# A change to a kernel

A Trainium2 kernel in raw Bass. Each change is traced through the code before it is run; then its result is given, and at the end why.

## The inputs

From the reference program:

~~~python
kernel_name = 'mk_gnn_resnorm_d4_gnn_r8_47b7a5'
~~~

The reference program's inputs, by name, type and shape:

~~~text
x: float32 [12500, 64]
src: int32 [412500]
dst: int32 [412500]
edge_attr_32: float32 [412500, 32]
edge_type_64: int32 [412500]
edge_weight1: float32 [412500, 1]
L0_gnn_basis: float32 [64, 64, 64]
L0_gnn_comp: float32 [64, 64]
L0_gnn_bias: float32 [64]
L0_gnn_res_w: float32 [64, 64]
L0_gnn_res_b: float32 [64]
L0_gnn_gamma: float32 [64]
L0_gnn_beta: float32 [64]
L1_gnn_W1: float32 [64, 128]
L1_gnn_b1: float32 [128]
L1_gnn_W2: float32 [128, 64]
L1_gnn_b2: float32 [64]
L2_gnn_mW1: float32 [160, 128]
L2_gnn_mb1: float32 [128]
L2_gnn_mW2: float32 [128, 64]
L2_gnn_mb2: float32 [64]
L2_gnn_uW1: float32 [128, 128]
L2_gnn_ub1: float32 [128]
L2_gnn_uW2: float32 [128, 64]
L2_gnn_ub2: float32 [64]
~~~

## The kernel

This version passes the check below. Parts that the changes do not touch are left out, as marked.

~~~python
import numpy as np
import concourse.bass as bass
from concourse import mybir
from contextlib import ExitStack
F32 = mybir.dt.float32
I32 = mybir.dt.int32
BF16 = mybir.dt.bfloat16
ALU = mybir.AluOpType
ACT = mybir.ActivationFunctionType
AX = mybir.AxisListType
N = 12500
E = 412500
P = 128
NT = 98
NP = NT * P
LAST = N - (NT - 1) * P
K = 24
KB = 26
EB = K * P
NB = 135
NR = 64
NQ = K // 4
ACCW = NP + P
NPAD = NB * EB - E
# ... lines 25 to 42 stand in the diff
        def sb(name, shape, dt=F32):
            return ctx.enter_context(nc.sbuf_tensor(name, shape, dt))
        def dram(name, shape, dt=F32):
            return nc.dram_tensor(name, shape, dt).ap()
        Yd = dram("Yd", (NP, NR * 64))
        Td = dram("Td", (NP, 64))
        Ud = dram("Ud", (NP, 64))
# ... lines 50 to 68 stand in the diff
        acc = sb("acc", [P, ACCW])
        vb = sb("vb", [P, 10 * 128])
        wA = sb("wA", [P, 256])
        wB = sb("wB", [P, 512])
        wC = sb("wC", [P, 512])
# ... lines 74 to 81 stand in the diff
        x3 = X[:, :].rearrange("p (t f) -> p t f", f=64)
        z65 = Z[:, :].rearrange("p (t f) -> p t f", f=65)
        z3 = z65[:, :, 0:64]
        B3 = [big[:, NT * 64 * q:NT * 64 * (q + 1)].rearrange("p (t f) -> p t f", f=64) for q in range(2)]
        def bc_f(v, t=NT, f=64):
            return v.unsqueeze(2).to_broadcast([P, t, f])
        def bc_t(v, t, f):
            return v.unsqueeze(1).to_broadcast([P, t, f])
        stored = ctx.enter_context(nc.semaphore("stored"))
        DENSE = {}
        def phase(names, body):
# ... lines 93 to 99 left out
            DENSE.update({n: ctx.enter_context(nc.semaphore(n)) for n in names if n not in DENSE})
# ... lines 101 to 103 left out
        GENERAL = ["sa", "sb", "st", "sv", "su", "sn", "sz", "sl", "sq", "sr", "sx", "sw", "sk"]
        def edge_phase(names, body, *swdge):
# ... lines 106 to 125 stand in the diff
            return v if type(v) is int else e.snap(v)
        def chain(eng, sem):
            n = [0]
            def link(ins):
                n[0] += 1
                ins.then_inc(sem, 1)
                eng.wait_ge(sem, n[0])
# ... lines 133 to 136 left out
        def ytab(sm, block, s):
            def loc(name, shape, dt=F32):
                return s.enter_context(nc.sbuf_tensor(name, shape, dt))
# ... lines 140 to 143 left out
            xB = [loc(f"xB{q}", [P, 4 * P], BF16) for q in range(2)]
            R = [loc(f"R{q}", [P, 4096], BF16) for q in range(3)]
# ... lines 146 to 159 stand in the diff
                return PS[c][:, :].rearrange("p (o r) -> p r o", r=64)
# ... lines 161 to 167 left out
            def _(e):
                def load(g):
                    t0, n = GRP[g]
                    if g >= 2:
                        e.wait_ge(sm["sp"], 7 * (g - 1))
                    for h in (LO, HI):
                        e.dma_start(xt[g % 2][h, 0:n * P], xT[:, t0 * P:(t0 + n) * P]).then_inc(sm[f"x{g % 2}"], 16)
                for q in range(4):
# ... lines 176 to 189 stand in the diff
                    store(e, t)
# ... lines 191 to 193 left out
            def _(e):
                link = chain(e, sm["sp"])
# ... lines 196 to 204 stand in the diff
                           lambda: nc.gpsimd.tensor_scalar(lo_, lo_, -0.5, None, ALU.is_lt),
                           lambda: nc.gpsimd.tensor_scalar(hi_, hi_, -0.5, None, ALU.is_lt),
# ... lines 207 to 263 left out
            def _(e):
                nc.vector.memset(ones[:, :], 1.0)
                for c in range(9):
                    if c < 8:
                        e.wait_ge(sm["w0"], c + 1)
                        nc.vector.tensor_tensor(Wt[c], wps(c), R3[0][:, :, 8 * c:8 * c + 8],
                                                ALU.subtract).then_inc(sm["w1"], 1)
                    if c:
                        o = slice(8 * c - 8, 8 * c)
                        e.wait_ge(sm["w2"], c)
                        nc.vector.tensor_tensor(Wt[c - 1][LO], Wt[c - 1][LO], R3[1][LO, :, o],
                                                ALU.subtract).then_inc(sm["w3"], 1)
                nc.vector.tensor_copy(R[2][HI, :], R[0][HI, :]).then_inc(sm["ws"], 1)
# ... lines 277 to 286 stand in the diff
                evac(e, 0, "cv", nc.vector.tensor_copy, range(8, NT - 8))
                e.wait_ge(sm["fl"], 13)
# ... lines 289 to 295 stand in the diff
                loads = [(vec(i), l0v[i:i + 1, :].to_broadcast([P, 64])) for i in range(4)]
                loads += [(vec(V_B1, 128), l1b1.to_broadcast([P, 128])), (vec(V_B2), l1b2.to_broadcast([P, 64])),
# ... lines 298 to 301 left out
                for c in range(10):
                    if c < 8:
                        e.wait_ge(sm["we"], c + 1)
                        nc.scalar.activation(R3[0][:, :, 8 * c:8 * c + 8], wps(c), ACT.Copy).then_inc(sm["w0"], 1)
                    if 1 <= c < 9:
                        e.wait_ge(sm["w1"], c)
                        nc.scalar.activation(R3[1][:, :, 8 * c - 8:8 * c], Wt[c - 1], ACT.Copy).then_inc(sm["w2"], 1)
                    if c >= 2:
                        e.wait_ge(sm["w3"], c - 1)
                        nc.scalar.activation(R3[2][LO, :, 8 * c - 16:8 * c - 8], Wt[c - 2][LO], ACT.Copy).then_inc(sm["ws"], 1)
                evac(e, 1, "ca", lambda d, sr: nc.scalar.activation(d, sr, ACT.Copy), range(NT))
                e.wait_ge(sm["v"], 16 * len(loads))
        phase(["wq0", "wq1", "wq2", "wq3", "wc", "we", "l", "go", "v", "sl", "w0", "w1", "w2", "w3", "ws", "x0", "x1", "sp", "d", "fl", "fc", "fm", "m", "cv", "ca", "y0", "y1", "y2", "y3"], ytab)
        def typed_pass(sm, block, s):
# ... lines 316 to 417 stand in the diff
                        e.wait_ge(sm["mul"], b)
                    if not last:
                        prep(b + 1, 1 - j, 16 * (i + 1 + j), reg(e, b + 2))
                    e.wait_ge(sm["cm0"], c1)
# ... lines 422 to 480 stand in the diff
            def body(sm, block, s):
                wz = big[:, 0:NT * 96].bitcast(BF16).rearrange("p (t f) -> p t f", f=192)
                HB = HD + P - D
                b0 = NT * 96 + HB // 2
                buf = [big[:, NT * 96:b0].bitcast(BF16),
# ... lines 486 to 493 stand in the diff
                pa = [PS[j][:, 0:192] for j in range(2)]
                pt = [PS[2 + j][0:64, 0:D] for j in range(2)]
                def load(e, h, b, j, i):
                    u = 2 * j + h
# ... lines 498 to 504 stand in the diff
                            if c < PC_N:
                                nc.scalar.activation(wz[:, PC[c], 0:64], z3[:, PC[c], :], ACT.Copy).then_inc(sm["s1"], 1)
                            if c:
                                e.wait_ge(sm["s2"], c)
# ... lines 509 to 515 stand in the diff
                    for u in range(3):
                        nc.vector.memset(buf[u][:, HD:HB], 0.0).then_inc(sm["zf"], 1)
                    for c in range(PC_N + 1):
                        if c < PC_N:
# ... lines 520 to 522 left out
                            nc.vector.tensor_tensor(rest[c % 2], z3[:, PC[c], :], wz[:, PC[c], 0:64],
                                                    ALU.subtract).then_inc(sm["s2"], 1)
                        if c:
                            e.wait_ge(sm["s3"], c)
                            nc.vector.tensor_tensor(wz[:, PC[c - 1], 128:192], rest[(c - 1) % 2], wz[:, PC[c - 1], 64:128],
                                                    ALU.subtract).then_inc(sm["s5"], 1)
                    e.wait_ge(sm["s2"], PC_N)
# ... lines 530 to 536 stand in the diff
                        nc.vector.tensor_tensor(dst, dst, pt[j], ALU.add).then_inc(sm["ct"], 1)
                    def turn(b, j, i):
# ... lines 539 to 545 left out
                        nc.vector.tensor_copy(t, pa[j][0:D, 0:64]).then_inc(sm["ce"], 1)
                        for q in (1, 2):
                            e.wait_ge(sm["ce"], 8 * b + (17 + q))
                            nc.vector.tensor_tensor(t, t, pa[j][0:D, 64 * q:64 * q + 64], ALU.add).then_inc(sm["ce"], 1)
                        for q in (0, 1):
                            e.wait_ge(sm["ce"], 8 * b + (20 + 2 * q))
                            nc.vector.tensor_copy(p[:, 64 * q:64 * q + 64], t).then_inc(sm["ce"], 1)
# ... lines 553 to 560 stand in the diff
                    e.wait_ge(sm["zf"], 3)
                    def place(b, j):
                        e.wait_ge(sm["ce"], 8 * b + 24)
                        e.wait_ge(sm["ct"], b + 1)
                        for q in range(3):
                            last = nc.tensor.matmul(pt[j], tp[j][0:D, 64 * q:64 * q + 64], sel[j][0:D, :],
                                                    start=(q == 0), stop=(q == 2))
                        last.then_inc(sm["tr"], 1)
                    def turn(b, j, i):
                        e.wait_ge(sm["ce"], 8 * b + 4)
                        for h in range(2):
                            e.wait_ge(sm[f"w{2 * j + h}"], 16 * i + 16)
                            for c in range(NT // 2):
                                t = NT // 2 * h + c
                                if type(b) is int and t % PT == 0:
                                    e.wait_ge(sm["s5"], t // PT + 1)
                                last = nc.tensor.matmul(pa[j], buf[2 * j + h][:, D * c:D * c + P], wz[:, t, :],
                                                        start=(t == 0), stop=(t == NT - 1))
# ... lines 579 to 586 stand in the diff
# ... lines 587 to 599 left out
        def general(sm, table, typed, wide, stores=0):
            F = P if wide else 65 if typed else 64
# ... lines 602 to 609 left out
            def chunks(e, f):
# ... lines 611 to 677 left out
            def vector(e):
# ... lines 679 to 687 left out
                    def link(ins):
                        n[0] += 1
                        ins.then_inc(sm["sr"], 1)
                        e.wait_ge(sm["sr"], c * L + n[0])
# ... lines 692 to 699 left out
                    nc.vector.tensor_copy(dB, dF.to_broadcast([P, P])).then_inc(sm["sb"], 1)
# ... lines 701 to 721 left out
                def g(t):
                    e.wait_ge(sm["st"], t + (NB * K + 1))
                    dst = acc[0:F, bass.ds(t * P, P)]
# ... lines 725 to 727 left out
        PT = 14
        NPC = NT // PT
        PC = [slice(p * PT, (p + 1) * PT) for p in range(NPC)]
        def ln_vector(e, link, sm, src, d, sq, pre=None):
# ... lines 732 to 751 left out
        def dense0(sm, block, s):
# ... lines 753 to 764 left out
            def at(p):
                return -(-PT * (p + 1) // 4) - 1
# ... lines 767 to 895 left out
        def dense1(sm, block, s):
# ... lines 897 to 917 left out
            def _(e):
                e.wait_ge(sm["w"], 48)
                def first(g):
# ... lines 921 to 1077 left out
        def wide(sm, block, s):
# ... lines 1079 to 1082 left out
            gv = [G[j][:, 0:K * P].rearrange("p (k n) -> p k n", n=P) for j in range(2)]
# ... lines 1084 to 1094 left out
            def sync(e):
                for j in range(2):
# ... lines 1097 to 1103 stand in the diff
                def turn(b, j, i):
                    if type(b) is not int or b + 2 < NB:
                        e.wait_ge(sm["x2"], reg(e, b + 2))
                        load(b + 2, j)
# ... lines 1108 to 1114 stand in the diff
                e.wait_ge(sm["dq"], 16 * NB)
            def gpsimd(e):
                def turn(b, j, i):
                    if not at(b, 0):
                        e.wait_ge(sm["x2"], reg(e, b))
                    e.wait_ge(sm[f"m{j}"], 16 * i + 16)
                    e.sem_inc(sm["pool"], 1)
                    for k in range(KL if at(b, NB - 1) else K):
# ... lines 1123 to 1129 stand in the diff
                def prep(j, loaded, n, row):
# ... lines 1131 to 1133 left out
                    nc.vector.tensor_tensor(rel[j][:, 0:K], mt[j][:, 2 * K:3 * K],
                                            mt[j][:, 3 * K:3 * K + 1].to_broadcast([P, K]), ALU.subtract).then_inc(sm["rel"], 1)
# ... lines 1136 to 1156 left out
                def add(b, n):
                    at = e.value_load(basei[0:1, bass.ds(b, 1)], min_val=0, max_val=N)
                    e.wait_ge(sm["tr"], n)
                    dst = acc[:, bass.ds(at, P)]
                    nc.vector.tensor_tensor(dst, dst, turned, ALU.add).then_inc(sm["acc"], 1)
                def turn(b, j, i):
                    first, last, b = at(b, 0), at(b, NB - 1), reg(e, b)
# ... lines 1164 to 1182 left out
                    low(1, n)
# ... lines 1184 to 1190 stand in the diff
                def load(b, j):
                    for h in range(2):
                        at = e.value_load(halfi[0:1, bass.ds(2 * b + h, 1)], min_val=0, max_val=N)
                        e.dma_start(qw[j][h][0:HR, :], Qd[bass.ds(at, HR), :]).then_inc(sm[f"f{j}"], 16)
# ... lines 1195 to 1200 left out
                def turn(b, j, i):
                    n = reg(e, b + 1)
                    high(0, n)
                    if at(b, NB - 1):
                        middle(0, n)
                        return
                    high(1, n)
                    middle(0, n)
                    high(2, reg(e, b + 2))
                    middle(1, n)
                    middle(2, n)
                    if type(b) is not int or b + 2 < NB:
# ... lines 1213 to 1219 stand in the diff
                        k = C * q + c
# ... lines 1221 to 1234 left out
                def turn(b, j, i):
                    first, last, b = at(b, 0), at(b, NB - 1), reg(e, b)
                    nxt = 1 if at(b, NB - 2) else 0 if last else ST
                    n = reg(e, b + 1)
                    if not first:
                        turned_sum(b)
                    for q in range(1 if last else ST):
                        e.wait_ge(sm[f"o{q}"], n)
                        agg(j, q, KL if last else K)
                        if q == 0 and nxt:
                            e.wait_ge(sm[f"f{1 - j}"], 48 * (i + j) + 48)
                        if q < nxt:
                            pre(1 - j, q)
                e.wait_ge(sm["w"], 64)
                e.wait_ge(sm["f0"], 48)
# ... lines 1250 to 1256 stand in the diff
        def dense2(sm, block, s):
# ... lines 1258 to 1266 left out
            def at(p):
                return -(-PT * (p + 1) // 4) + 2
# ... lines 1269 to 1277 left out
            def _(e):
                e.wait_ge(sm["w"], 64)
                def first(g):
# ... lines 1281 to 1327 left out
            def _(e):
                link = chain(e, sm["d"])
                def one(g):
# ... lines 1331 to 1335 left out
                    nc.vector.tensor_tensor(c[:, 0:n, 64:128], c[:, 0:n, 64:128], r, ALU.add).then_inc(sm["c1"], 1)
# ... lines 1337 to 1369 left out
            def _(e):
# ... lines 1371 to 1393 left out
# ... lines 1394 to 1400 stand in the diff
        phase(["w", "zw", "o", "p", "q", "t", "h", "z", "c", "a"], dense1)
        edge_phase(["w0", "w1", "w2", "w3", "fr", "s1", "s2", "s3", "s5", "zf", "ce", "ct", "tr"], conv(Ud, 1, 16 * (NPC + 13)))
        phase(["w", "zq", "oz", "ep", "eq", "o0", "o1", "o2", "pe", "ev", "xt", "xc", "pp", "d", "v", "r", "ld", "lq",
               "xb", "tv"], dense1b)
        edge_phase(["m0", "m1", "f0", "f1", "dq", "w", "io", "ot", "oh", "rel", "pool", "ag", "tr", "sm", "acc"] + [
# ... lines 1406 to 1413 stand in the diff
    import concourse.bacc as _bacc
    from concourse.bass_utils import run_bass_kernel_spmd as _run
# ... lines 1416 to 1421 stand in the diff
    ef[:E] = g["edge_attr_32"]
# ... lines 1423 to 1445 stand in the diff
        "compT": g["L0_gnn_comp"].T,
        "l0v": np.stack([g["L0_gnn_bias"], g["L0_gnn_res_b"], g["L0_gnn_gamma"], g["L0_gnn_beta"]]),
# ... lines 1448 to 1472 left out
~~~

## The check

Each version is built for the chip and then run in the instruction-level simulator with its race detector on. The run must end, and the outputs must be finite and agree with the reference within bounds. A version can fail by a data race, a semaphore race, a deadlock, NaN or inf, wrong values, a read of memory that it has not written, or a refusal by the build. The simulator fills memory that was never written with NaN and refuses most reads of bytes that still belong to an earlier tile.

## Change 1, to the kernel above

~~~diff
--- before.py
+++ after.py
@@ -25,18 +25,25 @@
 KL = -(-E // P) - (NB - 1) * K
 FAR = 1 << 20
 NCH = NB * K
-MW = 5 * K + 1
+MW = 4 * K + 1
+KA = 25
+NA = -(-E // (P * KA))
+LA = -(-E // P) - (NA - 1) * KA
+NPA = NA * KA * P - E
+NCA = NA * KA
+MA = 5 * KA + 1
 W = 5
-D = K * W
+D = KA * W
 HD = NT // 2 * D
 GN = 4
-GC = K // GN
-TR = K // 3
-RS = GC * ((W + 1) * NT + P)
+GC = KA // GN
+GM = KA - (GN - 1) * GC
+TR = -(-KA // 3)
+RS = GM * ((W + 1) * NT + P)
 PC_N = 7
 GRP = [(g * 4, min(4, NT - g * 4)) for g in range((NT + 3) // 4)]
 EPS = 1e-5
-def build(nc, x, xT, meta, dstp, d0, d0s, jrow, half, dstr, wgt, efT, base, ident, iota, basis, compT, l0v, res_wT,
+def build(nc, x, xT, meta, metaA, dstp, d0, d0s, jrow, half, dstr, wgt, efT, base, basa, ident, iota, basis, compT, l0v, res_wT,
           W1, l1b1, W2, l1b2, mW1, mb1, mW2, mb2, uW1, ub1, uW2, ub2, out):
     ctx = ExitStack()
     with ctx:
@@ -50,19 +57,20 @@
         Pd = dram("Pd", (NP, P))
         Qd = dram("Qd", (NP + P, P))
         Ad = dram("Ad", (NP + P, P))
-        Aj = [dram(f"Aj{j}", (NB // 2 + 1, P, 2 * HD), BF16) for j in range(2)]
+        Aj = [dram(f"Aj{j}", (NA // 2 + 1, P, 2 * HD), BF16) for j in range(2)]
         idt = sb("idt", [P, P])
         io = sb("io", [P, P])
         ones = sb("ones", [P, P])
         basei = sb("basei", [P, NB + 1], I32)
-        basef = sb("basef", [P, NB + 1])
+        basea = sb("basea", [P, NA + 1], I32)
+        basef = sb("basef", [P, NA + 1])
         X = sb("X", [P, NT * 64])
         Z = sb("Z", [P, NT * 65])
         deg = sb("deg", [P, NT])
         flagi = sb("flagi", [1, 1], I32)
         pcol = sb("pcol", [P, 1])
         halfi = sb("halfi", [1, 2 * NB + 4], I32)
-        slot = sb("slot", [P, NB])
+        slot = sb("slot", [P, NA])
         dinv = sb("dinv", [P, NT])
         st1 = sb("st1", [P, NT])
         st2 = sb("st2", [P, NT])
@@ -74,8 +82,8 @@
         big = sb("big", [P, 4 * KB * P])
         G = [big[:, j * KB * P:(j + 1) * KB * P] for j in range(2)]
         OH = [big[:, (j + 2) * KB * P:(j + 3) * KB * P] for j in range(2)]
-        mt = [sb(f"mt{j}", [P, MW], I32) for j in range(2)]
-        ix = [sb(f"ix{j}", [P, K], I32) for j in range(2)]
+        mt = [sb(f"mt{j}", [P, MA], I32) for j in range(2)]
+        ix = [sb(f"ix{j}", [P, KA], I32) for j in range(2)]
         rel = [sb(f"rel{j}", [P, K]) for j in range(2)]
         PT_ = ctx.enter_context(nc.psum_tensor("ps", [P, 4096], F32))
         PS = [PT_[:, 512 * i:512 * (i + 1)] for i in range(8)]
@@ -106,20 +114,20 @@
             own = {n: ctx.enter_context(nc.semaphore(f"p{len(used)}_{n}")) for n in ("sg", "sh", "sc") + swdge}
             used.append(own)
             phase(GENERAL + names, lambda sm, block, s: body(sm | own, block, s))
-        def blocks(e, turn, between=None):
+        def blocks(e, turn, count, between=None):
             turn(0, 0, 0)
             if between:
                 between()
-            with e.Fori(0, NB // 2, 1) as i:
+            with e.Fori(0, count // 2, 1) as i:
                 turn(2 * i + 1, 1, i)
                 turn(2 * i + 2, 0, i + 1)
-        def short_blocks(e, turn):
+        def short_blocks(e, turn, count):
             turn(0, 0, 0)
-            with e.Fori(0, NB // 2 - 1, 1) as i:
+            with e.Fori(0, count // 2 - 1, 1) as i:
                 turn(2 * i + 1, 1, i)
                 turn(2 * i + 2, 0, i + 1)
-            turn(NB - 2, 1, NB // 2 - 1)
-            turn(NB - 1, 0, NB // 2)
+            turn(count - 2, 1, count // 2 - 1)
+            turn(count - 1, 0, count // 2)
         def at(b, n):
             return type(b) is int and b == n
         def reg(e, v):
@@ -146,14 +154,14 @@
             st = [OH[0], G[0], OH[1], G[1]]
             Wt = [big[:, 8192 + c * 512:8704 + c * 512].rearrange("p (r o) -> p r o", o=8) for c in range(8)]
             R3 = [R[q][:, :].rearrange("p (r o) -> p r o", o=64) for q in range(3)]
-            da, di = acc[:, 0:NCH], acc[:, NCH:2 * NCH].bitcast(I32)
-            lo_, hi_ = acc[:, NCH:2 * NCH], acc[:, 2 * NCH:3 * NCH]
-            d0i, df = acc[:, 2 * NCH:3 * NCH + 1].bitcast(I32), Z[:, 0:NCH + 1]
+            da, di = acc[:, 0:NCA], acc[:, NCA:2 * NCA].bitcast(I32)
+            lo_, hi_ = acc[:, NCA:2 * NCA], acc[:, 2 * NCA:3 * NCA]
+            d0i, df = acc[:, 2 * NCA:3 * NCA + 1].bitcast(I32), Z[:, 0:NCA + 1]
             cnt = st1[:, 0:1]
             bas = big[0:64, 0:8192].rearrange("b (o i) -> b o i", i=P)
             cT = wA[0:64, 0:64]
-            sl, sj = wB[0:D, 0:2 * NB].bitcast(I32), wB[0:D, 2 * NB:2 * NB + 1]
-            sa, sb_ = wC[0:D, 0:NB], wC[0:D, NB:2 * NB]
+            sl, sj = wB[0:D, 0:2 * NA].bitcast(I32), wB[0:D, 2 * NA:2 * NA + 1]
+            sa, sb_ = wC[0:D, 0:NA], wC[0:D, NA:2 * NA]
             H = 2048
             LO, HI = slice(0, 64), slice(64, P)
             def wps(c):
@@ -176,14 +184,15 @@
                     e.dma_start(big[0:64, 2048 * q:2048 * (q + 1)], basis[:, 2048 * q:2048 * (q + 1)]).then_inc(sm[f"wq{q}"], 16)
                 load(0)
                 load(1)
-                loads = [(pcol[:, :], iota[0:1, :].rearrange("a b -> b a")), (basei[:, :], base.to_broadcast([P, NB + 1])),
+                loads = [(pcol[:, :], iota[0:1, :].rearrange("a b -> b a")), (basea[:, :], basa.to_broadcast([P, NA + 1])),
+                         (basei[:, :], base.to_broadcast([P, NB + 1])),
                          (sl, d0s), (sj, jrow), (io[:, :], iota), (idt[:, :], ident), (halfi[:, :], half), (X[:, :], x)]
                 for d, sr in loads:
                     e.dma_start(d, sr).then_inc(sm["l"], 16)
                 e.wait_ge(sm["l"], 16 * len(loads))
                 e.sem_inc(sm["go"], 1)
                 e.dma_start(di, dstp).then_inc(sm["d"], 16)
-                e.dma_start(d0i, d0.to_broadcast([P, NCH + 1])).then_inc(sm["d"], 16)
+                e.dma_start(d0i, d0.to_broadcast([P, NCA + 1])).then_inc(sm["d"], 16)
                 for t in range(NT):
                     if t % 4 == 2 and t // 4 + 2 < len(GRP):
                         load(t // 4 + 2)
@@ -196,9 +205,9 @@
                 flags = chain(e, sm["fl"])
                 outside = (lambda: nc.gpsimd.tensor_copy(da, di),
                            lambda: nc.gpsimd.tensor_copy(df, d0i),
-                           lambda: nc.gpsimd.tensor_tensor(lo_, da, df[:, 0:NCH], ALU.subtract),
-                           lambda: nc.gpsimd.tensor_tensor(hi_, df[:, 1:NCH + 1], da, ALU.subtract),
-                           lambda: nc.gpsimd.tensor_tensor(da, df[:, 1:NCH + 1], df[:, 0:NCH], ALU.subtract),
+                           lambda: nc.gpsimd.tensor_tensor(lo_, da, df[:, 0:NCA], ALU.subtract),
+                           lambda: nc.gpsimd.tensor_tensor(hi_, df[:, 1:NCA + 1], da, ALU.subtract),
+                           lambda: nc.gpsimd.tensor_tensor(da, df[:, 1:NCA + 1], df[:, 0:NCA], ALU.subtract),
                            lambda: nc.gpsimd.tensor_scalar(da, da, (W + 1) / 2, None, ALU.subtract),
                            lambda: nc.gpsimd.tensor_tensor(da, da, da, ALU.mult),
                            lambda: nc.gpsimd.tensor_scalar(da, da, (W / 2) ** 2, None, ALU.is_gt),
@@ -277,10 +286,10 @@
                 evac(e, 0, "cv", nc.vector.tensor_copy, range(8))
                 e.wait_ge(sm["go"], 1)
                 link = chain(e, sm["sl"])
-                link(nc.vector.tensor_copy(basef[:, :], basei[:, :]))
-                nc.vector.scalar_tensor_tensor(out=sa, in0=sl[:, 0:NB], scalar=sj, in1=basef[0:D, 0:NB], op0=ALU.add,
+                link(nc.vector.tensor_copy(basef[:, :], basea[:, :]))
+                nc.vector.scalar_tensor_tensor(out=sa, in0=sl[:, 0:NA], scalar=sj, in1=basef[0:D, 0:NA], op0=ALU.add,
                                                op1=ALU.subtract)
-                link(nc.vector.tensor_tensor(sb_, sl[:, NB:2 * NB], sl[:, 0:NB], ALU.subtract))
+                link(nc.vector.tensor_tensor(sb_, sl[:, NA:2 * NA], sl[:, 0:NA], ALU.subtract))
                 link(nc.vector.tensor_scalar(sb_, sb_, sj, None, ALU.is_gt))
                 link(nc.vector.scalar_tensor_tensor(out=sa, in0=sa, scalar=1.0, in1=sb_, op0=ALU.add, op1=ALU.mult))
                 nc.vector.tensor_scalar(slot[0:D, :], sa, 1.0, None, ALU.subtract)
@@ -289,7 +298,7 @@
                 nc.vector.tensor_reduce(cnt, da, AX.X, ALU.add).then_inc(sm["fc"], 1)
                 evac(e, 0, "cv", nc.vector.tensor_copy, range(NT - 8, NT))
                 e.wait_ge(sm["fm"], 1)
-                nc.vector.tensor_scalar(flagi[:, :], PS[0][0:1, 0:1], float(NPAD), None, ALU.subtract)
+                nc.vector.tensor_scalar(flagi[:, :], PS[0][0:1, 0:1], float(NPA), None, ALU.subtract)
             @block.scalar
             def _(e):
                 e.dma_start(cT, compT).then_inc(sm["wc"], 16)
@@ -316,102 +325,106 @@
             table = Yd.rearrange("n (r o) -> (n r) o", o=64)
             def loc(name, shape, dt=F32):
                 return s.enter_context(nc.sbuf_tensor(name, shape, dt))
-            gv = [big[:, K * 65 * j:K * 65 * (j + 1)].rearrange("p (k f) -> p k f", f=65) for j in range(2)]
-            o0, o1 = K * 130, K * 130 + K * P
+            gv = [big[:, KA * 65 * j:KA * 65 * (j + 1)].rearrange("p (k f) -> p k f", f=65) for j in range(2)]
+            o0, o1 = KA * 130, KA * 130 + KA * P
             oh = big[:, o0:o1].rearrange("p (k n) -> p k n", n=P)
             aj = [Z[:, 0:HD].bitcast(BF16), big[:, o1:o1 + HD].bitcast(BF16)]
-            aw = [a.rearrange("p (c t s d) -> p t c s d", c=NT, t=TR, s=3) for a in aj]
+            aw = [a.rearrange("p (c k d) -> p c k d", c=NT, k=KA) for a in aj]
             ring = [loc(f"ring{j}", [P, RS], BF16) for j in range(2)]
-            one = [ring[j][:, 0:GC * W * NT].rearrange("p (k v) -> p k v", v=W * NT) for j in range(2)]
-            oex = [ring[j][:, GC * W * NT:GC * (W + 1) * NT].rearrange("p (k v) -> p k v", v=NT) for j in range(2)]
-            olo = [ring[j][:, GC * (W + 1) * NT:RS].rearrange("p (k v) -> p k v", v=P) for j in range(2)]
-            rl = [loc(f"rl{j}", [P, K]) for j in range(2)]
-            cl = [loc(f"cl{j}", [P, 2 * K], I32) for j in range(2)]
-            vw = [loc(f"vw{j}", [P, 2 * K]) for j in range(2)]
-            TL = -(-KL // 3)
+            one = [ring[j][:, 0:GM * W * NT].rearrange("p (k v) -> p k v", v=W * NT) for j in range(2)]
+            oex = [ring[j][:, GM * W * NT:GM * (W + 1) * NT].rearrange("p (k v) -> p k v", v=NT) for j in range(2)]
+            olo = [ring[j][:, GM * (W + 1) * NT:RS].rearrange("p (k v) -> p k v", v=P) for j in range(2)]
+            rl = [loc(f"rl{j}", [P, KA]) for j in range(2)]
+            cl = [loc(f"cl{j}", [P, 2 * KA], I32) for j in range(2)]
+            vw = [loc(f"vw{j}", [P, 2 * KA]) for j in range(2)]
+            TL = -(-LA // 3)
+            chunks = [slice(GC * g, GC * (g + 1) if g < GN - 1 else KA) for g in range(GN)]
+            def copied(b, t):
+                return 3 * b + t // 3 + 1
             ag = [PS[0][0:65, P * j:P * (j + 1)] for j in range(2)]
-            pw = [PS[0][:, 2 * P + K * j:2 * P + K * (j + 1)] for j in range(2)]
+            pw = [PS[0][:, 2 * P + KA * j:2 * P + KA * (j + 1)] for j in range(2)]
             iof = PS[1][:, 0:W * NT]
             trip = [PT_[:, 1024 + 1536 * q:2560 + 1536 * q].rearrange("p (s x) -> p s x", s=3)[:, :, 0:W * NT].rearrange(
                 "p s (d c) -> p c s d", c=NT) for q in range(2)]
-            wgt_ = [mt[j][:, MW - K:MW].bitcast(F32) for j in range(2)]
+            wgt_ = [mt[j][:, MA - KA:MA].bitcast(F32) for j in range(2)]
             def two(v):
-                return v.rearrange("p (s k) -> p s k", k=K)
+                return v.rearrange("p (s k) -> p s k", k=KA)
             def sync(e):
                 def load(b, j):
-                    e.dma_start(mt[j][:, :], meta[b]).then_inc(sm[f"m{j}"], 16)
+                    e.dma_start(mt[j][:, :], metaA[b]).then_inc(sm[f"m{j}"], 16)
                 def store(b, j, i):
-                    if at(b, NB - 1):
-                        e.wait_ge(sm[f"av{(TL - 1) % 4}"], 2 * b + (TL + 3) // 4)
+                    if at(b, NA - 1):
+                        e.wait_ge(sm[f"av{(TL - 1) % 3}"], copied(b, TL - 1))
                     else:
-                        e.wait_ge(sm["av3"], reg(e, 2 * b + 2))
+                        e.wait_ge(sm[f"av{(TR - 1) % 3}"], reg(e, copied(b, TR - 1)))
                     e.dma_start(Aj[j][i], aj[j]).then_inc(sm[f"o{j}"], 16)
                 def turn(b, j, i):
-                    if type(b) is not int or b + 2 < NB:
+                    if type(b) is not int or b + 2 < NA:
                         b = reg(e, b)
                         e.wait_ge(sm["pw"], reg(e, b + 1))
                         load(b + 2, j)
                     store(b, j, i)
                 load(0, 0)
                 load(1, 1)
-                short_blocks(e, turn)
+                short_blocks(e, turn, NA)
                 for j in range(2):
-                    e.wait_ge(sm[f"m{j}"], 16 * (NB // 2 + 1 - j))
-                    e.wait_ge(sm[f"o{j}"], 16 * (NB // 2 + 2 - j))
+                    e.wait_ge(sm[f"m{j}"], 16 * (NA // 2 + 1 - j))
+                    e.wait_ge(sm[f"o{j}"], 16 * (NA // 2 + 2 - j))
             def gpsimd(e):
                 def turn(b, j, i):
                     if not at(b, 0):
                         e.wait_ge(sm["pe"], reg(e, b))
                     e.wait_ge(sm["ix"], reg(e, b + 1))
                     e.sem_inc(sm["pool"], 1)
-                    for k in range(KL if at(b, NB - 1) else K):
+                    for k in range(LA if at(b, NA - 1) else KA):
                         e.indirect_dma_start(
                             gv[j][:, k, 0:64], None, table,
                             bass.IndirectOffsetOnAxis(ap=ix[j][:, k:k + 1], axis=0)).then_inc(sm[f"g{j}"], 16)
-                short_blocks(e, turn)
+                short_blocks(e, turn, NA)
             def vector(e):
                 for h in range(4):
                     n = min(P, W * NT - P * h)
                     nc.vector.tensor_scalar(iof[:, P * h:P * h + n], io[:, 0:n], float(P * h), None,
                                             ALU.add).then_inc(sm["io"], 1)
-                nc.vector.memset(oex[1][:, GC - 1, :], 0.0).then_inc(sm["io"], 1)
-                nc.vector.memset(olo[1][:, GC - 1, :], 0.0).then_inc(sm["io"], 1)
+                nc.vector.memset(oex[1][:, GM - 1, :], 0.0).then_inc(sm["io"], 1)
+                nc.vector.memset(olo[1][:, GM - 1, :], 0.0).then_inc(sm["io"], 1)
                 for j in range(2):
                     nc.vector.memset(gv[j][:, :, 64:65], 1.0).then_inc(sm["io"], 1)
                 def prep(b, j, loaded, n):
                     e.wait_ge(sm[f"m{j}"], loaded)
-                    nc.vector.scalar_tensor_tensor(out=ix[j][:, :], in0=mt[j][:, 0:K], scalar=float(NR),
-                                                   in1=mt[j][:, K:2 * K], op0=ALU.mult, op1=ALU.add).then_inc(sm["ix"], 1)
-                    nc.vector.tensor_scalar(cl[j][:, 0:K], mt[j][:, 0:K], 7, None, ALU.logical_shift_right)
-                    nc.vector.tensor_scalar(cl[j][:, K:2 * K], mt[j][:, 0:K], P - 1, None, ALU.bitwise_and)
-                    nc.vector.tensor_tensor(vw[j][:, 0:K], mt[j][:, 2 * K:3 * K], mt[j][:, 3 * K:4 * K], ALU.subtract)
-                    nc.vector.tensor_tensor(vw[j][:, K:2 * K], mt[j][:, 3 * K + 1:4 * K + 1], mt[j][:, 2 * K:3 * K],
+                    nc.vector.scalar_tensor_tensor(out=ix[j][:, :], in0=mt[j][:, 0:KA], scalar=float(NR),
+                                                   in1=mt[j][:, KA:2 * KA], op0=ALU.mult, op1=ALU.add).then_inc(sm["ix"], 1)
+                    nc.vector.tensor_scalar(cl[j][:, 0:KA], mt[j][:, 0:KA], 7, None, ALU.logical_shift_right)
+                    nc.vector.tensor_scalar(cl[j][:, KA:2 * KA], mt[j][:, 0:KA], P - 1, None, ALU.bitwise_and)
+                    nc.vector.tensor_tensor(vw[j][:, 0:KA], mt[j][:, 2 * KA:3 * KA], mt[j][:, 3 * KA:4 * KA], ALU.subtract)
+                    nc.vector.tensor_tensor(vw[j][:, KA:2 * KA], mt[j][:, 3 * KA + 1:4 * KA + 1], mt[j][:, 2 * KA:3 * KA],
                                             ALU.subtract)
-                    nc.vector.tensor_tensor(rl[j][:, :], mt[j][:, 2 * K:3 * K], mt[j][:, 3 * K:3 * K + 1].to_broadcast([P, K]),
+                    nc.vector.tensor_tensor(rl[j][:, :], mt[j][:, 2 * KA:3 * KA], mt[j][:, 3 * KA:3 * KA + 1].to_broadcast([P, KA]),
                                             ALU.subtract).then_inc(sm["pr"], 1)
                     e.wait_ge(sm["pr"], n)
                     nc.vector.scalar_tensor_tensor(out=two(vw[j][:, :]), in0=two(vw[j][:, :]), scalar=float(NT),
-                                                   in1=bc_t(cl[j][:, 0:K], 2, K), op0=ALU.mult,
+                                                   in1=bc_t(cl[j][:, 0:KA], 2, KA), op0=ALU.mult,
                                                    op1=ALU.add).then_inc(sm["vw"], 1)
                 def group(j, g, n):
-                    r, k = g % 2, slice(GC * g, GC * (g + 1))
-                    nc.vector.tensor_tensor(one[r], bc_t(iof, GC, W * NT), bc_f(vw[j][:, k], GC, W * NT), ALU.is_equal)
-                    nc.vector.tensor_tensor(oex[r], bc_t(iof[:, 0:NT], GC, NT), bc_f(vw[j][:, K:2 * K][:, k], GC, NT),
-                                            ALU.is_equal)
-                    nc.vector.tensor_tensor(olo[r], bc_t(iof[:, 0:P], GC, P),
-                                            bc_f(cl[j][:, K:2 * K][:, k], GC, P), ALU.is_equal).then_inc(sm[f"gb{g}"], 1)
+                    r, k = g % 2, chunks[g]
+                    m = k.stop - k.start
+                    nc.vector.tensor_tensor(one[r][:, 0:m, :], bc_t(iof, m, W * NT), bc_f(vw[j][:, k], m, W * NT), ALU.is_equal)
+                    nc.vector.tensor_tensor(oex[r][:, 0:m, :], bc_t(iof[:, 0:NT], m, NT),
+                                            bc_f(vw[j][:, KA:2 * KA][:, k], m, NT), ALU.is_equal)
+                    nc.vector.tensor_tensor(olo[r][:, 0:m, :], bc_t(iof[:, 0:P], m, P),
+                                            bc_f(cl[j][:, KA:2 * KA][:, k], m, P), ALU.is_equal).then_inc(sm[f"gb{g}"], 1)
                 def add(b, j):
-                    at = e.value_load(basei[0:1, bass.ds(b, 1)], min_val=0, max_val=N)
+                    at = e.value_load(basea[0:1, bass.ds(b, 1)], min_val=0, max_val=N)
                     dst = acc[0:65, bass.ds(at, P)]
                     nc.vector.tensor_tensor(dst, dst, ag[j], ALU.add).then_inc(sm["acc"], 1)
                 def weight(j):
                     nc.vector.tensor_copy(pw[j], wgt_[j]).then_inc(sm["pw"], 1)
                 def turn(b, j, i):
-                    first, last, b = at(b, 0), at(b, NB - 1), reg(e, b)
-                    n, c0, c1, c2 = reg(e, b + 1), reg(e, 2 * b), reg(e, 2 * b + 1), reg(e, 2 * b + 2)
-                    kn = KL if last else K
+                    first, last, b = at(b, 0), at(b, NA - 1), reg(e, b)
+                    n, c0, c1, c2 = reg(e, b + 1), reg(e, 3 * b), reg(e, 3 * b + 1), reg(e, 3 * b + 2)
+                    kn = LA if last else KA
                     if not first:
-                        e.wait_ge(sm["cm2"], c0)
+                        e.wait_ge(sm["cm0"], c0)
                     e.wait_ge(sm["vw"], n)
                     group(j, 0, n)
                     if not first:
@@ -422,59 +435,61 @@
                     group(j, 1, n)
                     e.wait_ge(sm["pe"], n)
                     nc.vector.tensor_tensor(oh[:, 0:kn, :], bc_t(iof[:, 0:P], kn, P), bc_f(rl[j][:, 0:kn], kn, P), ALU.is_equal)
-                    if not last:
-                        e.wait_ge(sm["cm2"], c1)
-                        group(j, 2, n)
+                    e.wait_ge(sm["cm2"], c1)
+                    group(j, 2, n)
                     if not first:
                         add(b - 1, 1 - j)
                     if not last:
                         weight(1 - j)
-                        e.wait_ge(sm["cm0"], c2)
-                        group(j, 3, n)
-                    e.wait_ge(sm[f"g{j}"], 16 * K * i + 16 * kn)
+                    e.wait_ge(sm["cm1"], c2)
+                    group(j, 3, n)
+                    e.wait_ge(sm[f"g{j}"], 16 * KA * i + 16 * kn)
                     nc.vector.tensor_tensor(gv[j][:, 0:kn, 0:64], gv[j][:, 0:kn, 0:64], bc_f(pw[j][:, 0:kn], kn, 64),
                                             ALU.mult).then_inc(sm["mul"], 1)
                 e.wait_ge(sm["io"], 8)
                 prep(0, 0, 16, 1)
                 weight(0)
-                short_blocks(e, turn)
-                e.wait_ge(sm["pe"], NB + 1)
-                add(NB - 1, 0)
+                short_blocks(e, turn, NA)
+                e.wait_ge(sm["pe"], NA + 1)
+                add(NA - 1, 0)
             def tensor(e):
                 e.sem_inc(sm["pe"], 1)
                 def turn(b, j, i):
-                    first, last, b = at(b, 0), at(b, NB - 1), reg(e, b)
-                    n, done = reg(e, b + 1), [reg(e, 2 * b + h) for h in range(3)]
-                    for k in range(3 * TL if last else K):
-                        g, c, t = k // GC, k % GC, k // 3
+                    first, last, b = at(b, 0), at(b, NA - 1), reg(e, b)
+                    n, done = reg(e, b + 1), [reg(e, 3 * b + h) for h in range(4)]
+                    for k in range(LA if last else KA):
+                        g, t = min(k // GC, GN - 1), k // 3
+                        c = k - GC * g
                         r = g % 2
-                        q = 2 + 3 * (t % 2) + k % 3
+                        q = 2 + 3 * ((j + t) % 2) + k % 3
                         if c == 0:
                             e.wait_ge(sm[f"gb{g}"], n)
                         if k % 3 == 0:
                             if t >= 2 or not first:
-                                e.wait_ge(sm[f"av{(t + 2) % 4}"], done[(t + 2) // 4])
+                                e.wait_ge(sm[f"av{(t - 2) % 3}"], done[(t - 2) // 3 + 1])
                         nc.tensor.matmul(PS[q][:, 0:W * NT], olo[r][:, c, :], one[r][:, c, :], start=True, stop=False)
-                        pr, pc = (r, c - 1) if c else (1 - r, GC - 1)
+                        pr, pc = (r, c - 1) if c else (1 - r, GC - 1 if g else GM - 1)
                         mm = nc.tensor.matmul(PS[q][:, 0:NT], olo[pr][:, pc, :], oex[pr][:, pc, :], start=False, stop=True)
-                        if k % 3 == 2:
-                            mm.then_inc(sm[f"cm{t % 4}"], 1)
+                        if k % 3 == 2 or k == (LA if last else KA) - 1:
+                            mm.then_inc(sm[f"cm{t % 3}"], 1)
                     e.wait_ge(sm["mul"], n)
-                    kn = KL if last else K
+                    kn = LA if last else KA
                     for k in range(kn):
                         mm = nc.tensor.matmul(ag[j], gv[j][:, k, :], oh[:, k, :], start=(k == 0), stop=(k == kn - 1))
                     mm.then_inc(sm["pe"], 1)
-                short_blocks(e, turn)
+                short_blocks(e, turn, NA)
             def scalar(e):
                 e.sem_inc(sm["o0"], 16)
                 e.sem_inc(sm["o1"], 16)
                 def turn(b, j, i):
-                    done = [reg(e, 2 * b + h) for h in (1, 2)]
+                    done = [reg(e, 3 * b + h) for h in (1, 2, 3)]
                     e.wait_ge(sm[f"o{j}"], 16 * i + 16)
-                    for t in range(TL if at(b, NB - 1) else TR):
-                        e.wait_ge(sm[f"cm{t % 4}"], done[t // 4])
-                        nc.scalar.activation(aw[j][:, t], trip[t % 2], ACT.Copy).then_inc(sm[f"av{t % 4}"], 1)
-                short_blocks(e, turn)
+                    for t in range(TL if at(b, NA - 1) else TR):
+                        e.wait_ge(sm[f"cm{t % 3}"], done[t // 3])
+                        m = min(3, KA - 3 * t)
+                        nc.scalar.activation(aw[j][:, :, 3 * t:3 * t + m, :], trip[(j + t) % 2][:, :, 0:m, :],
+                                             ACT.Copy).then_inc(sm[f"av{t % 3}"], 1)
+                short_blocks(e, turn, NA)
             choose(sm, block, {"sync": sync, "gpsimd": gpsimd, "vector": vector, "tensor": tensor, "scalar": scalar},
                    general(sm, table, True, False))
         def conv(table, tag, stores):
@@ -486,8 +501,8 @@
                        s.enter_context(nc.sbuf_tensor(f"cb{tag}0", [P, HB], BF16))[:, :],
                        s.enter_context(nc.sbuf_tensor(f"cb{tag}1", [P, HB], BF16))[:, :],
                        Z[:, 0:HB // 2].bitcast(BF16)]
-                rest = [big[:, b0:b0 + PT * 64].rearrange("p (t f) -> p t f", f=64),
-                        s.enter_context(nc.sbuf_tensor(f"cr{tag}", [P, PT * 64], F32))[:, :].rearrange("p (t f) -> p t f", f=64)]
+                rest = [s.enter_context(nc.sbuf_tensor(f"cr{tag}{j}", [P, PT * 64], F32))[:, :].rearrange("p (t f) -> p t f", f=64)
+                        for j in range(2)]
                 tt = [s.enter_context(nc.sbuf_tensor(f"ct{tag}{j}", [P, 64], F32)) for j in range(2)]
                 tp = [s.enter_context(nc.sbuf_tensor(f"cp{tag}{j}", [P, 192], BF16)) for j in range(2)]
                 sel = [s.enter_context(nc.sbuf_tensor(f"cs{tag}{j}", [P, D], BF16)) for j in range(2)]
@@ -498,7 +513,7 @@
                     e.wait_ge(sm["fr"], 2 * b + (h + 1))
                     e.dma_start(buf[u][:, 0:HD], Aj[j][i][:, HD * h:HD * (h + 1)]).then_inc(sm[f"w{u}"], 16)
                 def sync(e):
-                    blocks(e, lambda b, j, i: load(e, 0, b, j, i))
+                    blocks(e, lambda b, j, i: load(e, 0, b, j, i), NA)
                 def scalar(e):
                     def split():
                         for c in range(PC_N + 1):
@@ -509,7 +524,7 @@
                                 nc.scalar.activation(wz[:, PC[c - 1], 64:128], rest[(c - 1) % 2], ACT.Copy).then_inc(sm["s3"], 1)
                         e.wait_ge(sm["s1"], PC_N)
                         e.wait_ge(stored, stores)
-                    blocks(e, lambda b, j, i: load(e, 1, b, j, i), split)
+                    blocks(e, lambda b, j, i: load(e, 1, b, j, i), NA, split)
                 def vector(e):
                     e.sem_inc(sm["ce"], 16)
                     e.sem_inc(sm["ct"], 2)
@@ -530,7 +545,7 @@
                     e.wait_ge(stored, stores)
                     nc.vector.memset(buf[3][:, HD:HB], 0.0).then_inc(sm["zf"], 1)
                     def add(b, j):
-                        at = e.value_load(basei[0:1, bass.ds(b, 1)], min_val=0, max_val=N)
+                        at = e.value_load(basea[0:1, bass.ds(b, 1)], min_val=0, max_val=N)
                         e.wait_ge(sm["tr"], b + 3)
                         e.wait_ge(sm["ct"], b + 2)
                         dst = acc[0:64, bass.ds(at, D)]
@@ -553,8 +568,8 @@
                             e.wait_ge(sm["ce"], 8 * b + (21 + 2 * q))
                             nc.vector.tensor_tensor(p[:, 128:192] if q else t, t, p[:, 64 * q:64 * q + 64],
                                                     ALU.subtract).then_inc(sm["ce"], 1)
-                    blocks(e, turn)
-                    add(NB - 1, 0)
+                    blocks(e, turn, NA)
+                    add(NA - 1, 0)
                 def tensor(e):
                     e.sem_inc(sm["tr"], 2)
                     e.sem_inc(sm["fr"], 4)
@@ -579,8 +594,8 @@
                             last.then_inc(sm["fr"], 1)
                             if h == 0 and (type(b) is not int or b):
                                 place(b - 1, 1 - j)
-                    blocks(e, turn, lambda: e.wait_ge(sm["zf"], 4))
-                    place(NB - 1, 0)
+                    blocks(e, turn, NA, lambda: e.wait_ge(sm["zf"], 4))
+                    place(NA - 1, 0)
                 choose(sm, block, {"sync": sync, "vector": vector, "tensor": tensor, "scalar": scalar},
                        general(sm, table, False, False, stores))
             return body
@@ -1097,7 +1112,7 @@
                     for h in range(2):
                         e.dma_start(qw[j][h][HR:P, :], mW1[128:160, :]).then_inc(sm["w"], 16)
                 def load(b, j):
-                    e.dma_start(mt[j][:, :], meta[b]).then_inc(sm[f"m{j}"], 16)
+                    e.dma_start(mt[j][:, 0:MW], meta[b]).then_inc(sm[f"m{j}"], 16)
                     e.dma_start(dr[:, :], dstr[b].to_broadcast([HR, K * P])).then_inc(sm["dq"], 16)
                     e.dma_start(te[j][HR:P, :].rearrange("f (c n) -> f c n", n=P),
                                 efT[b].rearrange("c f n -> f c n")).then_inc(sm[f"f{j}"], 16)
@@ -1108,7 +1123,7 @@
                 load(0, 0)
                 e.wait_ge(sm["ot"], 1)
                 load(1, 1)
-                short_blocks(e, turn)
+                short_blocks(e, turn, NB)
                 for j in range(2):
                     e.wait_ge(sm[f"m{j}"], 16 * (NB // 2 + 1 - j))
                     e.wait_ge(sm[f"f{j}"], 48 * (NB // 2 + 1 - j))
@@ -1123,7 +1138,7 @@
                         e.indirect_dma_start(gv[j][:, k, :], None, Pd,
                                              bass.IndirectOffsetOnAxis(ap=mt[j][:, k:k + 1], axis=0)
                                              ).then_inc(sm[f"g{j}"], 16)
-                short_blocks(e, turn)
+                short_blocks(e, turn, NB)
             def vector(e):
                 e.sem_inc(sm["x2"], 1)
                 nc.vector.tensor_copy(ioP, io[:, :]).then_inc(sm["io"], 1)
@@ -1184,7 +1199,7 @@
                     low(2, n)
                 e.wait_ge(sm["io"], 1)
                 prep(0, 16, 1, 16)
-                short_blocks(e, turn)
+                short_blocks(e, turn, NB)
                 add_parts(NB)
                 add(NB - 1, NB)
             def scalar(e):
@@ -1213,7 +1228,7 @@
                         load(b + 2, j)
                 load(0, 0)
                 load(1, 1)
-                short_blocks(e, turn)
+                short_blocks(e, turn, NB)
             def tensor(e):
                 def pre(j, q):
                     for c in range(C):
@@ -1250,7 +1265,7 @@
                 e.wait_ge(sm["ot"], 1)
                 for q in range(ST):
                     pre(0, q)
-                short_blocks(e, turn)
+                short_blocks(e, turn, NB)
                 turned_sum(NB)
             choose(sm, block, {"sync": sync, "gpsimd": gpsimd, "vector": vector, "tensor": tensor, "scalar": scalar},
                    general(sm, Pd, False, True))
@@ -1394,7 +1409,7 @@
                 roots(e, sm, 1, st2[:, :])
                 roots(e, sm, 2, st2[:, :])
         edge_phase(["m0", "m1", "o0", "o1", "ix", "pool", "mul", "pe", "io", "pw", "pr", "vw", "acc"] + [
-            f"{n}{t}" for n in ("cm", "av", "gb") for t in range(4)], typed_pass, "g0", "g1")
+            f"{n}{t}" for n, c in (("cm", 3), ("av", 3), ("gb", 4)) for t in range(c)], typed_pass, "g0", "g1")
         phase(["w", "x0", "x1", "x2", "one", "cv", "pe", "rl", "y", "bd", "bq", "ss", "sc", "at2", "zx", "d", "v", "r", "ld", "lq",
                "dg", "tv", "o", "at", "ac"], dense0)
         edge_phase(["w0", "w1", "w2", "w3", "fr", "s1", "s2", "s3", "s5", "zf", "ce", "ct", "tr"], conv(Td, 0, 16 * NPC))
@@ -1406,8 +1421,8 @@
             f"{n}{q}" for n in ("p", "x", "hi", "y", "c", "o") for q in range(3)], wide, "g0", "g1", "si")
         phase(["w", "o", "p1", "p2", "p3", "p4", "c1", "c2", "c3", "c4", "cp", "d", "v", "r", "ld", "lq",
                "sv", "tv"], dense2)
-def _blocks(a, fill):
-    full = np.empty(((NB + 2) * EB,), a.dtype)
+def _blocks(a, fill, NB=NB, K=K):
+    full = np.empty(((NB + 2) * K * P,), a.dtype)
     full[:E], full[E:] = a.reshape(-1), fill
     return full.reshape(NB + 2, K, P).transpose(0, 2, 1)
 def kernel(**inputs):
@@ -1416,6 +1431,8 @@
     g = {k: np.asarray(v) for k, v in inputs.items()}
     src, dst, typ = (_blocks(g[n], f) for n, f in (("src", np.arange(NPAD + 2 * EB) * 97 % N), ("dst", FAR),
                                                    ("edge_type_64", 0)))
+    srcA, dstA, typA = (_blocks(g[n], f, NA, KA) for n, f in (("src", np.arange(NPA + 2 * KA * P) * 97 % N), ("dst", FAR),
+                                                              ("edge_type_64", 0)))
     xp = np.zeros((NP, 64), np.float32)
     xp[:N] = g["x"]
     ef = np.zeros(((NB + 2) * EB, 32), np.float32)
@@ -1423,23 +1440,28 @@
     base = np.zeros((1, NB + 1), np.int32)
     base[0, :NB] = g["dst"][::EB]
     base[0, NB] = N
-    d0 = np.full(((NB + 2) * K + 1,), N, np.int32)
+    basa = np.full((1, NA + 1), N, np.int32)
+    basa[0, :NA] = g["dst"][::KA * P]
+    d0 = np.full((max((NB + 2) * K, (NA + 2) * KA) + 1,), N, np.int32)
     d0[:-(-E // P)] = g["dst"][::P]
+    d0a = np.stack([d0[KA * b:KA * b + KA + 1] for b in range(NA + 2)])
     d0b = np.stack([d0[K * b:K * b + K + 1] for b in range(NB + 2)])
     arrays = {
         "x": xp.reshape(NT, P, 64).transpose(1, 0, 2).reshape(P, NT * 64),
         "xT": xp.T,
-        "meta": np.concatenate([src, typ, dst, np.broadcast_to(d0b[:, None, :], (NB + 2, P, K + 1)),
-                                _blocks(g["edge_weight1"], 0).view(np.int32)], axis=2),
-        "d0": d0[None, :NCH + 1],
+        "meta": np.concatenate([src, typ, dst, np.broadcast_to(d0b[:, None, :], (NB + 2, P, K + 1))], axis=2),
+        "metaA": np.concatenate([srcA, typA, dstA, np.broadcast_to(d0a[:, None, :], (NA + 2, P, KA + 1)),
+                                 _blocks(g["edge_weight1"], 0, NA, KA).view(np.int32)], axis=2),
+        "d0": d0[None, :NCA + 1],
         "half": d0[None, :(NB + 2) * K:K // 2],
         "dstr": dst.transpose(0, 2, 1).reshape(NB + 2, 1, EB),
-        "d0s": np.concatenate([np.repeat(d0[o:o + NCH].reshape(NB, K), W, axis=1).T for o in range(2)], axis=1),
-        "jrow": np.tile(np.arange(W, dtype=np.float32), K)[:, None],
-        "dstp": dst[:NB].transpose(1, 0, 2).reshape(P, NB * K),
+        "d0s": np.concatenate([np.repeat(d0[o:o + NCA].reshape(NA, KA), W, axis=1).T for o in range(2)], axis=1),
+        "jrow": np.tile(np.arange(W, dtype=np.float32), KA)[:, None],
+        "dstp": dstA[:NA].transpose(1, 0, 2).reshape(P, NCA),
         "wgt": _blocks(g["edge_weight1"], 0),
 "efT": ef.reshape(NB + 2, K, P, 32).transpose(0, 1, 3, 2),
         "base": base,
+        "basa": basa,
         "ident": np.eye(P, dtype=np.float32),
         "iota": np.tile(np.arange(P, dtype=np.float32), (P, 1)),
         "basis": np.concatenate([g["L0_gnn_basis"].transpose(0, 2, 1)] * 2, axis=2).reshape(64, 8192),
~~~

### Trace

1. Hunks in order.
- Constants: `KA=25`, `NA`, `LA`, `NPA`, `NCA`, `MA`; `MW=4*K+1`, `D=KA*W`, `GM`, `TR`, `RS`; `metaA` and `basa` join `build`.
- Allocations: `Aj`, `basea`, `basef`, `slot`, `mt`, `ix`.
- `blocks`/`short_blocks` take a count.
- ytab: views by `NCA`/`NA`, an added `basea` load, flag operands, `NPA`.
- typed_pass: buffers, banks, `cm`/`av` modulo 3 instead of 4, unequal groups, one partial triple.
- conv: `rest` moves to own tensors, `basea`, `NA`.
- wide: loads `mt[j][:, 0:MW]`, passes `NB`.
- Host arrays.

2. Numbers. There are ceil(412500/128)=3223 columns. NA=129 (odd), LA=3223-3200=23, NPA=412800-412500=300, NCA=3225, MA=126, MW=97, D=125, HD=6125, GC=6, GM=7, TR=9, TL=8, RS=7*716=5012.

3. Do the views fit? In typed_pass, `gv` ends at 3250, `oh` at 6450 and `aj[1]` at 12575 of 13312; `aj[0]` uses 6125 of Z's 6370. `pw` ends at column 306 of bank 0. In conv, HB=6128 and b0=9408+3064=12472. The old place for `rest[0]` would have ended at 13368, past `big`; it now has its own tensor. Slices fit.

4. Does conv fit in SBUF? Printed base bytes per partition: small tiles, X, Z and halfi up to `st2` 56876, `acc` 50688, `vb` 5120, `wA/wB/wC` 5120, `big` 53248, `mt/ix/rel` 1400; sum 172452. Conv adds 24512+7168+512+768+500=33460, giving 205912. The Trainium skill puts the usable size at about 208 KiB (212992), so about 7 KiB is left. Typed_pass adds about 21.0 KB and is smaller. Locals of the dense phases are left out; their base grows by only 520 bytes.

5. Host shapes. `d0` has max(3288, 3275)+1=3289 entries; `d0a` needs 25*130+26=3276 and `d0b` 24*136+25=3289. `metaA` has 3*25+26+25=126=MA columns; `meta` has 72+25=97=MW. `d0s` is (125, 258) for `sl`; `jrow` is (125, 1). `_blocks` gets 6700 fill values for 419200-412500=6700 places. `basa` has 129 values plus N, and `basea` 130 columns. All match.

6. Does the flag still reach zero? Column 3222 has 44 pads, and columns 3223 and 3224 have 128 each: 300=NPA. The FAR pads are outside through `hi_`. The old count, 44+17*128=2220=NPAD, has the same form.

7. Triple counts. Nine triples give each `cm{t%3}` and `av{t%3}` three increments a block. The increment `k % 3 == 2 or k == ... - 1` fires at k=2,...,23 and then 24 for t=8. `copied(b,t)=3b+t//3+1` is exactly that count. In the last block, t=7 has k=21 and 22, and k=22 increments cm1 once. ACT waits `done[t//3]`=3b+1..3b+3, which agrees.

8. Bank reuse. The set is `(j+t)%2`; TR is odd, so t=8 of block b uses set j and t=0 of the next uses 1-j: alternation holds. PE at t=0 waits `av1 >= done[0]`=3b, the value after t=7 of block b-1, which used the same set. t=1 waits av2>=3b, after t=8. t=2 waits av0>=3b+1; t=8 waits av0>=3b+3. Each names the prior user, so PE never writes a set that ACT still reads.

9. Ring reuse, ring 0: group 0 of block b overwrites group 2 of b-1, whose last reader is column 18's spill matmul (t=6, cm0 becomes 3b). The wait is `cm0, c0`=3b. Group 2 overwrites group 0, last read by column 6 (t=2, cm2=3b+1); the wait is `cm2, c1`.
Ring 1: group 1 overwrites group 3 of b-1, last read by column 0 of block b at slot GM-1=6 (t=0, cm0=3b+1); the wait is `cm0, c1`. Group 3 overwrites group 1, last read by column 12 (t=4, cm1=3b+2); the wait is `cm1, c2`. The Trainium skill states that matmuls complete in program order, so one increment covers the earlier readers.

10. Could these waits close a cycle? Group 1 waits for t=0, which needs group 0 only. Group 2 waits for t=2 (k=6..8), needing groups 0 and 1 and copy t=0. Group 3 waits for t=4 (k=12..14), needing group 2. In the last block groups 2 and 3 now run unconditionally, and t=4 exists there, so the waits are met. No cycle.

11. First trip: column 0 of block 0 reads slot 6 of `oex[1]` and `olo[1]`; both are memset and `io` counts 4+2+2=8. Group 1 writes slots 0..5 only. For c=0 in later groups `GC - 1`=5 is the last slot of a six-column group; for g=0, `GM - 1`=6. Correct.

12. Last block: t=7 copies m=min(3,4)=3 columns, but PE wrote only k=21 and 22. Does ACT read unwritten PSUM? Set 1's third bank holds k=17 from t=5 of the same block, which increments cm2, and ACT has waited for that. So column 23 of `aj` receives stale finite data, and column 24 keeps block 126's. Does that reach the result? For both, d0 next minus d0 is N-N=0, so `is_gt` gives 0 and `slot` becomes -1; these rows are unselected provided the left-out `sel` compare against nonnegative iota works as with earlier pads. Finite times zero is zero.

13. Stores and loads. `store` waits av2>=3b+3, or av1>=384+2+1=387 at b=128, the last copy on an in-order engine. Loads: 65 even and 64 odd, so m0 ends at 16*65 and m1 at 16*64; o0 ends at 66*16 with its initial 16. `short_blocks` reaches b=126 in the loop, which loads 128, then 127 and 128. `g0` ends at 16*25*64+368, the wait's value.

14. Conv: column c=48 reads 6000..6128=HB, whose three tail elements are memset. Odd bf16 starts (125c) are legal: the Trainium skill asks only for element alignment. `pt` has 125 columns, `acc[..., ds(at, D)]` ends below 12672, and slot offsets are at most 124. `ag` windows need relative index at most 125, below 128.

15. Moved names: `basea` and `basei` are both loaded before `go`; `basef` is copied from `basea`, and the printed uses index NA. Wide's printed reads of `mt` go up to 3K+1, within 97 columns. The body of `general` is largely left out; whether it touches `meta`, `mt` or `basef` whole is not visible.

16. Weighing: no fault follows from the printed lines. The riskiest new access is the ACT read of the third bank in the last partial triple, closed by k=17's earlier write and the zero-width slots. The remaining risk is in left-out code and in space for unseen phases. The forecast is a pass.

Verdict before the run: it passes the check (chance of passing: 83 in 100).

### Result

The version failed with a data race.

~~~text
RaceCondition: Single-core race (core 0)
WRITE(big) without proper synchronization with prior op WRITE(big) which is DVE instruction #3522, but this WRITE is only synchronized with DVE instructions through #3521. The current op is SDMA packets on HWDGE queue of SP (qSPDynamicHW) engines 0,1,2,3,4,5,6,7,8,9,10,11,12,13,14,15 (#556 on engine 0).
The two writes touch different bytes of one aligned 4-byte SBUF block, which the hardware read-modify-writes as a unit.
Prior Instruction I-9367 : DVE Memset out=[dt.bfloat16@big_set+24941:[[26624, 128], [1, 3]]] mode=Const constant=0  update:S[zf]++1
Current Instruction I-9187 :  SP DMACopy wait:S[fr]>=1 out=[dt.bfloat16@big_set+18816:[[26624, 128], [1, 6125]]] in=[dt.bfloat16@Aj0_set:[[12250, 128], [1, 6125]]] queue=qSPDynamicHW mode=Copy oob_is_err=True cce_op=AluOpType.bypass single_packet=False ant_dge_precooked=True  update:S[w0]+=16
~~~

## Trying a fix

The message sets the first load of `buf[0]`, on SP behind `S[fr]>=1` only, against the DVE memset of its tail; both are writes of `big`. With `D=125`, `HD = 49*125 = 6125` is odd. The load writes bf16 elements 0..6124 and `buf[u][:, HD:HB]` writes 6125..6127, so 6124 and 6125 lie in one 4-byte block. Before, `HD` was 5880 and the boundary fell between blocks. `D = KA * W` set it off. The four initial `fr` counts let every first load go without the memset. A repair must order each buffer's first load after its memset. `load` serves all four buffers and both queues. Buffers 0 to 2 need `zf` at 3, buffer 3 needs 4; waiting for 4 at block 0 would deadlock `split`. Typed_pass's DMA destinations and its `aj` views have whole 4-byte bounds.

~~~diff
--- before.py
+++ after.py
@@ -511,4 +511,5 @@
                 def load(e, h, b, j, i):
                     u = 2 * j + h
+                    e.wait_ge(sm["zf"], 4 if u == 3 else 3)
                     e.wait_ge(sm["fr"], 2 * b + (h + 1))
                     e.dma_start(buf[u][:, 0:HD], Aj[j][i][:, HD * h:HD * (h + 1)]).then_inc(sm[f"w{u}"], 16)
~~~

Each load now follows the tail memset of its buffer, and later loads follow it too, since `zf` never falls within the phase. The first three memsets need nothing from SP or ACT. The fourth needs `split`, which ACT finishes before its load of buffer 3, so no cycle forms. The fourth increment follows the three counted ones on DVE. No space is added. The remaining risk is a later fault from odd bf16 offsets or left-out code. Chance of passing: 82 in 100.

The patched version passed the check.

The run confirms that with both `zf` waits the race is gone and no deadlock follows; the patched version was not run on a chip. This cures the fault by ordering each first load after its memset. "Buffers 0 to 2 need `zf` at 3" is too strong: buffer `u` needs `u + 1`, so the first loads of buffers 0 and 1 also wait for memsets of other buffers. "A repair must order each buffer's first load after its memset" is too strong as well: a boundary between whole 4-byte blocks, as before the change, would also keep the two writes apart. The 4 for buffer 3 was not tested alone.

## Why change 1 failed

The deciding rule comes from the message: a compute engine's write and a DMA's write to different bytes of one aligned 4-byte SBUF block need an order between them, because the hardware "read-modify-writes" that block "as a unit". Before the change no wait ordered these writes either; only the even boundary kept them in separate words.

The message states this of the hardware, but the run was in the simulator, so it does not show whether a chip would lose bytes here.

The trace in hindsight. Step 14 went wrong. It had the decisive facts, "three tail elements are memset" and "Odd bf16 starts (125c) are legal", but took element alignment as the whole question. That rule concerns whether one access is legal, and the odd starts considered were the matmul's reads. The trace never paired the memset starting at `HD` with the DMA ending at `HD`, nor asked which wait orders them.

The printed lines could have answered it: before the patched version, `zf` was waited on only by tensor, in `e.wait_ge(sm["zf"], 3)` and in `lambda: e.wait_ge(sm["zf"], 4)`. Comparing the old and new `HD` for parity would have raised the question of a shared word.

Step 16 ranked the stale third bank as the riskiest access, which was the wrong place. Its conclusion that no fault follows, and with it the forecast of a pass, fell with the omission in step 14.

To carry over. When a change of size or offset makes the boundary between a compute engine's write and a DMA's write fall inside an aligned 4-byte SBUF word, as an odd element count does in a word-aligned 2-byte buffer, check that something orders them, because for such a pair this checker treats the aligned 4-byte SBUF word as one unit even when no byte overlaps.
